# Raw Bass GRU over 512 steps: paired time steps, on-chip weight transposes and column reordering, three-part bfloat16 biases, five hand-synchronised engines

A Trainium2 kernel in raw Bass, reviewed for correctness before it was run.

## The reference

~~~python
import numpy as np
import jax
import jax.numpy as jnp
def _softmax(x, axis=-1):
    return jax.nn.softmax(x, axis=axis)
def _gelu(x):
    return jax.nn.gelu(x, approximate=True)
def _silu(x):
    return jax.nn.silu(x)
def _sigmoid(x):
    return jax.nn.sigmoid(x)
def _layernorm(x, axis=-1, eps=1e-05):
    m = jnp.mean(x, axis=axis, keepdims=True)
    v = jnp.var(x, axis=axis, keepdims=True)
    return (x - m) / jnp.sqrt(v + eps)
def _scatter_add(tgt, idx, src, axis=0):
    return tgt.at[idx].add(src)
def _segment_sum(src, seg, n):
    return jax.ops.segment_sum(src, seg, n)
kernel_name = 'mk_cond_resid_d1_seqx_r2_73e926'
def setup_inputs(seed: int=0):
    np.random.seed(seed)
    _w = jnp.asarray
    def _rec_inputs():
        import jax
        import jax.numpy as jnp
        _rk = jax.random.key(seed)
        x = 0.0001044 + 1 * jax.random.normal(jax.random.fold_in(_rk, 1), (16, 512, 512), jnp.float32)
        _lenS = 512 - jax.random.randint(jax.random.fold_in(_rk, 7), (16,), 0, max(1, 512 // 4) + 1, jnp.int32)
        _lenS2 = 512 - jax.random.randint(jax.random.fold_in(_rk, 8), (16,), 0, max(1, 512 // 4) + 1, jnp.int32)
        cond_1024 = 0.00141218 + 0.997886 * jax.random.normal(jax.random.fold_in(_rk, 11), (16, 512), jnp.float32)
        return (x, cond_1024)
    x, cond_1024 = _rec_inputs()
    def _L0_cond_setup():
        import jax, jax.numpy as jnp
        import numpy as np
        B, T, C = (64, 256, 512)
        key = jax.random.key(seed)
        ks = jax.random.split(key, 17)
        s_in = 1.0 / np.sqrt(C)
        def lin(kw, kb, fan_in):
            s = 1.0 / np.sqrt(fan_in)
            W = jax.random.uniform(kw, (C, fan_in), jnp.float32, -s, s)
            b = jax.random.uniform(kb, (C,), jnp.float32, -s, s)
            return (W, b)
        Wxz, bxz = lin(ks[0], ks[1], C)
        Whz, bhz = lin(ks[2], ks[3], C)
        Wxr, bxr = lin(ks[4], ks[5], C)
        Whr, bhr = lin(ks[6], ks[7], C)
        Wxh, bxh = lin(ks[8], ks[9], C)
        Whh, bhh = lin(ks[10], ks[11], C)
        Whq, bhq = lin(ks[12], ks[13], C)
        X = jax.random.normal(ks[14], (B, T, C), jnp.float32)
        h0 = jax.random.normal(ks[15], (B, C), jnp.float32)
        return {'X': X, 'h0': h0, 'Wxz': Wxz, 'bxz': bxz, 'Whz': Whz, 'bhz': bhz, 'Wxr': Wxr, 'bxr': bxr, 'Whr': Whr, 'bhr': bhr, 'Wxh': Wxh, 'bxh': bxh, 'Whh': Whh, 'bhh': bhh, 'Whq': Whq, 'bhq': bhq}
    _L0_cond_all = _L0_cond_setup()
    _L0_cond_in = {k: v for k, v in _L0_cond_all.items() if k in ('Wxz', 'bxz', 'Whz', 'bhz', 'Wxr', 'bxr', 'Whr', 'bhr', 'Wxh', 'bxh', 'Whh', 'bhh', 'Whq', 'bhq')}
    del _L0_cond_all
    return {'x': x, 'cond_1024': cond_1024, 'L0_cond_Wxz': _L0_cond_in['Wxz'], 'L0_cond_bxz': _L0_cond_in['bxz'], 'L0_cond_Whz': _L0_cond_in['Whz'], 'L0_cond_bhz': _L0_cond_in['bhz'], 'L0_cond_Wxr': _L0_cond_in['Wxr'], 'L0_cond_bxr': _L0_cond_in['bxr'], 'L0_cond_Whr': _L0_cond_in['Whr'], 'L0_cond_bhr': _L0_cond_in['bhr'], 'L0_cond_Wxh': _L0_cond_in['Wxh'], 'L0_cond_bxh': _L0_cond_in['bxh'], 'L0_cond_Whh': _L0_cond_in['Whh'], 'L0_cond_bhh': _L0_cond_in['bhh'], 'L0_cond_Whq': _L0_cond_in['Whq'], 'L0_cond_bhq': _L0_cond_in['bhq']}
def reference(x, cond_1024, L0_cond_Wxz, L0_cond_bxz, L0_cond_Whz, L0_cond_bhz, L0_cond_Wxr, L0_cond_bxr, L0_cond_Whr, L0_cond_bhr, L0_cond_Wxh, L0_cond_bxh, L0_cond_Whh, L0_cond_bhh, L0_cond_Whq, L0_cond_bhq):
    import jax
    import jax.numpy as jnp
    def _L0_cond_ref(X, h0, Wxz, bxz, Whz, bhz, Wxr, bxr, Whr, bhr, Wxh, bxh, Whh, bhh, Whq, bhq):
        import jax, jax.numpy as jnp
        import numpy as np
        B, T, C = (64, 256, 512)
        Xz = jnp.einsum('btc,hc->tbh', X, Wxz) + bxz
        Xr = jnp.einsum('btc,hc->tbh', X, Wxr) + bxr
        Xh = jnp.einsum('btc,hc->tbh', X, Wxh) + bxh
        def step(H, xs):
            xz, xr, xh = xs
            Z = jax.nn.sigmoid(xz + H @ Whz.T + bhz)
            R = jax.nn.sigmoid(xr + H @ Whr.T + bhr)
            H_tilda = jnp.tanh(xh + R * H @ Whh.T + bhh)
            H_new = Z * H + (1.0 - Z) * H_tilda
            Y = H_new @ Whq.T + bhq
            return (H_new, Y)
        _, Ys = jax.lax.scan(step, h0, (Xz, Xr, Xh))
        return jnp.transpose(Ys, (1, 0, 2))
    x = x + _L0_cond_ref(x, cond_1024, L0_cond_Wxz, L0_cond_bxz, L0_cond_Whz, L0_cond_bhz, L0_cond_Wxr, L0_cond_bxr, L0_cond_Whr, L0_cond_bhr, L0_cond_Wxh, L0_cond_bxh, L0_cond_Whh, L0_cond_bhh, L0_cond_Whq, L0_cond_bhq)
    return x
_drawn_inputs = setup_inputs
def setup_inputs(seed=0):
    import zlib
    import numpy as np
    out = dict(_drawn_inputs(seed))
    spreads = {}
    factors = {'cond_1024': 3.353,
     'L0_cond_bxz': 22.801,
     'L0_cond_Whz': 4.098,
     'L0_cond_bhz': 24.378,
     'L0_cond_Wxr': 8.0,
     'L0_cond_bxr': 200.0,
     'L0_cond_Whr': 8.0,
     'L0_cond_bhr': 200.0,
     'L0_cond_bxh': 4.701,
     'L0_cond_bhh': 4.614}
    for name, (base, spread) in spreads.items():
        noise = np.random.default_rng([zlib.crc32(name.encode()), seed]).standard_normal(out[name].shape)
        drawn = base * np.exp(spread * noise) if base else spread * noise
        out[name] = jnp.asarray(drawn.astype(out[name].dtype))
    for name, factor in factors.items():
        out[name] = (out[name] * factor).astype(out[name].dtype)
    return out
~~~

## The kernel

A first version; none has passed the check yet.

The kernel computes `x + GRU(x)` with the hidden state kept on chip in a channel-on-partition layout (channel `4p + m`), so that it serves directly as the stationary operand. Two time steps share a 32-row group, and the four 128-column output groups go to the four PSUM quadrants. Input projections for the next pair and the output projection of the previous pair fill the gaps of the recurrence. Matmuls stay in fp32, and each bias enters as three bfloat16 parts through a ones matmul that opens each accumulation group.

~~~python
from contextlib import ExitStack
import concourse.bass as bass
from concourse import mybir
F32 = mybir.dt.float32
BF16 = mybir.dt.bfloat16
ALU = mybir.AluOpType
ACT = mybir.ActivationFunctionType
P = 128
G = 4
Q = 32
BLOCK_PAIRS = 8
HALF = BLOCK_PAIRS // 2
R, Z, H = range(3)
X_UNITS = [(g, u) for g in (R, Z, H) for u in range(G + 1)]
Y_UNITS = [("y", u) for u in range(G + 1)]
def gru(nc, x, h0, w_x, b_x, w_h, b_h, w_q, b_q, out):
    batch, steps, chans = x.shape
    assert chans == G * P and 2 * batch == Q
    pairs = steps // 2
    blocks = pairs // BLOCK_PAIRS
    fill = Y_UNITS + X_UNITS
    gaps = [[fill[0:2], fill[2:10]], [fill[10:12], fill[12:20]]]
    with ExitStack() as ctx:
        def sb(name, shape, dt=F32):
            return ctx.enter_context(nc.sbuf_tensor(name, shape, dt))
        def sem(name):
            return ctx.enter_context(nc.semaphore(name))
        mats = [*w_x, *w_h, w_q]
        w_raw = sb("w_raw", [P, len(mats), G, chans])
        w_mov = sb("w_mov", [P, len(mats), G, chans])
        ident = sb("ident", [P, P])
        bias_raw = sb("bias_raw", [P, 4, chans])
        bias_rest = sb("bias_rest", [P, 4, chans])
        bias_part = sb("bias_part", [P, 3, 4, chans], BF16)
        bias_mov = sb("bias_mov", [P, 4, chans], BF16)
        ones = sb("ones", [P, Q], BF16)
        x_in = sb("x_in", [P, BLOCK_PAIRS, P])
        y_out = sb("y_out", [P, BLOCK_PAIRS, P])
        x_t = sb("x_t", [P, 4, G, Q])
        h0_in = sb("h0_in", [P, P])
        state = sb("state", [P, 16 + G * Q])
        reset_state = sb("reset_state", [P, 16 + G * Q])
        state_pair = sb("state_pair", [P, 2, G, 2, 16])
        pre_t = [sb(f"pre_t{g}", [P, G, 2, 16]) for g in range(3)]
        r_gate = sb("r_gate", [P, G, 16])
        z_gate = sb("z_gate", [P, G, 16])
        z_not = sb("z_not", [P, G, 16])
        cand = sb("cand", [P, G, 16])
        kept = sb("kept", [P, G, 16])
        fresh = sb("fresh", [P, G, 16])
        pre = [[ctx.enter_context(nc.psum_tensor(f"pre{g}{n}", [P, 512], F32)) for n in range(2)]
               for g in range(3)]
        y_ps = ctx.enter_context(nc.psum_tensor("y_ps", [P, 512], F32))
        spare = ctx.enter_context(nc.psum_tensor("spare", [P, 512], F32))
        banks = [pre[0][0], pre[0][1], pre[1][0], pre[1][1], pre[2][0], pre[2][1], y_ps, spare]
        zeroed = sem("zeroed")
        ident_ready = sem("ident_ready")
        w_loaded = [sem(f"w_loaded{m}") for m in range(len(mats))]
        bias_loaded = sem("bias_loaded")
        bias_step = sem("bias_step")
        bias_ready = sem("bias_ready")
        h0_loaded = sem("h0_loaded")
        w_turned = sem("w_turned")
        w_copied = [sem("w_copied_dve"), sem("w_copied_act")]
        x_loaded = [sem("x_loaded0"), sem("x_loaded1")]
        x_turned = sem("x_turned")
        pre_done = [sem("r_pre_done"), sem("z_pre_done"), sem("h_pre_done")]
        pre_turned = [sem("r_pre_turned"), sem("z_pre_turned"), sem("h_pre_turned")]
        r_ready = sem("r_ready")
        z_ready = sem("z_ready")
        z_not_ready = sem("z_not_ready")
        cand_ready = sem("cand_ready")
        reset_ready = sem("reset_ready")
        kept_ready = sem("kept_ready")
        fresh_ready = sem("fresh_ready")
        state_ready = sem("state_ready")
        pair_ready = sem("pair_ready")
        y_done = sem("y_done")
        y_added = sem("y_added")
        stored = [sem("stored0"), sem("stored1")]
        block = ctx.enter_context(nc.Block())
        def cols(t):
            return t[:, 16:16 + G * Q].rearrange("p (m c) -> p m c", m=G)[:, :, 0:16]
        def window(t, m, s):
            a = Q * m + 16 - 16 * s
            return t[:, a:a + Q]
        def by_block(t):
            return t.rearrange("p (i m) -> p m i", m=G)
        def w_copy(n):
            to, of = w_mov[:, n // G, n % G, :], banks[n % 8][:]
            if n // G < 6:
                to = to.rearrange("p (j m i) -> p j m i", j=G, m=G)
                of = of.rearrange("p (j i m) -> p j m i", j=G, m=G)
            return to, of
        x_v = x.rearrange("b (h q s) (j n) -> h s j b q n", q=HALF, s=2, j=G)
        out_v = out.rearrange("b (h q s) (j n) -> h s j b q n", q=HALF, s=2, j=G)
        @block.sync
        def _(sp):
            def load(half, i):
                for s in range(2):
                    for j in range(G):
                        p = Q * j + 16 * s
                        sp.dma_start(x_in[p:p + 16, half * HALF:(half + 1) * HALF, :],
                                     x_v[2 * i + half, s, j]).then_inc(x_loaded[half], 16)
            def store(half, i):
                for s in range(2):
                    for j in range(G):
                        p = Q * j + 16 * s
                        sp.dma_start(out_v[2 * i + half, s, j],
                                     y_out[p:p + 16, half * HALF:(half + 1) * HALF, :]
                                     ).then_inc(stored[half], 16)
            def turn(i, last):
                for half in range(2):
                    sp.wait_ge(y_added, i * BLOCK_PAIRS + (half + 1) * HALF)
                    store(half, i)
                    if not last:
                        load(half, i + 1)
            sp.wait_ge(zeroed, 1)
            for j in range(G):
                sp.dma_start(h0_in[Q * j:Q * j + 16, :], h0[:, P * j:P * (j + 1)]).then_inc(h0_loaded, 16)
            for a in range(3):
                for g in range(4):
                    if g < 3:
                        sp.dma_start(bias_raw[Q * a:Q * a + 1, g, :], b_x[g].rearrange("(a n) -> a n", a=1)
                                     ).then_inc(bias_loaded, 16)
                    sp.dma_start(bias_raw[Q * a + 1:Q * a + 2, g, :],
                                 (b_h[g] if g < 3 else b_q).rearrange("(a n) -> a n", a=1)
                                 ).then_inc(bias_loaded, 16)
            load(0, 0)
            load(1, 0)
            with sp.Fori(0, blocks - 1) as i:
                turn(i, last=False)
            turn(blocks - 1, last=True)
            for half in range(2):
                sp.wait_ge(stored[half], blocks * 8 * 16)
        @block.gpsimd
        def _(pool):
            nc.gpsimd.memset(h0_in[:], 0.0)
            nc.gpsimd.memset(bias_raw[:], 0.0).then_inc(zeroed, 1)
            nc.gpsimd.memset(ident[:], 0.0).then_inc(ident_ready, 1)
            pool.wait_ge(ident_ready, 1)
            nc.gpsimd.affine_select(out=ident[:], in_=ident[:], compare_op=ALU.not_equal, fill=1.0,
                                    base=0, pattern=[[-1, P]], channel_multiplier=1
                                    ).then_inc(ident_ready, 1)
            def turn(i, first):
                for k in range(BLOCK_PAIRS):
                    for s in range(2):
                        pool.wait_ge(state_ready, i * 2 * BLOCK_PAIRS + 2 * k + s + 2)
                        if s == 0 and not (first and k < 2):
                            pool.wait_ge(y_done, i * BLOCK_PAIRS + k - 1)
                        nc.gpsimd.tensor_copy(state_pair[:, k % 2, :, s, :], cols(state)
                                              ).then_inc(pair_ready, 1)
            turn(0, first=True)
            with pool.Fori(1, blocks) as i:
                turn(i, first=False)
        @block.tensor
        def _(pe):
            def unit(what, u, k, s_buf):
                if what == "y":
                    dst, bias, mat, stat = y_ps, 3, 6, state_pair[:, s_buf]
                else:
                    dst, bias, mat, stat = pre[what][k % 2], what, what, x_t[:, k % 4]
                for j in range(G):
                    o = dst[Q * j:Q * (j + 1), 0:P]
                    if u == 0:
                        mm = nc.tensor.matmul(o, ones[:], bias_mov[:, bias, P * j:P * (j + 1)],
                                              start=True, stop=False, skip_group_check=True)
                    else:
                        m = u - 1
                        st = stat[:, m].rearrange("p s b -> p (s b)") if what == "y" else stat[:, m, :]
                        mm = nc.tensor.matmul(o, st, w_mov[:, mat, m, P * j:P * (j + 1)],
                                              start=False, stop=(m == G - 1), skip_group_check=True)
                return mm
            def recur(g, src, k, s):
                for m in range(G):
                    for j in range(G):
                        mm = nc.tensor.matmul(pre[g][k % 2][Q * j:Q * (j + 1), 0:P], window(src, m, s),
                                              w_mov[:, 3 + g, m, P * j:P * (j + 1)], start=False,
                                              stop=(m == G - 1), skip_group_check=True)
                mm.then_inc(pre_done[g], 1)
            def run(units, i, k, first, last):
                for what, u in units:
                    if what == "y":
                        if first and k == 0:
                            continue
                        if u == 0:
                            pe.wait_ge(pair_ready, i * 2 * BLOCK_PAIRS + 2 * k)
                            if not (first and k == 1):
                                pe.wait_ge(y_added, i * BLOCK_PAIRS + k - 1)
                        mm = unit(what, u, k - 1, (k - 1) % 2)
                        if u == G:
                            mm.then_inc(y_done, 1)
                    else:
                        if last and k == BLOCK_PAIRS - 1:
                            continue
                        if what == R and u == 1:
                            pe.wait_ge(x_turned, i * BLOCK_PAIRS + k + 2)
                        unit(what, u, k + 1, None)
            def turn(i, first, last):
                for k in range(BLOCK_PAIRS):
                    for s in range(2):
                        t = i * 2 * BLOCK_PAIRS + 2 * k + s
                        pe.wait_ge(state_ready, t + 1)
                        recur(R, state, k, s)
                        recur(Z, state, k, s)
                        run(gaps[s][0], i, k, first, last)
                        pe.wait_ge(reset_ready, t + 1)
                        recur(H, reset_state, k, s)
                        run(gaps[s][1], i, k, first, last)
            pe.wait_ge(ident_ready, 2)
            for n in range(len(mats) * G):
                mat, m = divmod(n, G)
                if m == 0:
                    pe.wait_ge(w_loaded[mat], 16)
                if n >= 8:
                    pe.wait_ge(w_copied[n % 2], (n - 8) // 2 + 1)
                for j in range(G):
                    w = w_raw[:, mat, j, :].rearrange("p (c m) -> p m c", m=G)[:, m, :]
                    mm = nc.tensor.transpose(banks[n % 8][:, P * j:P * (j + 1)], w, ident[:])
                mm.then_inc(w_turned, 1)
            for e in range(2):
                pe.wait_ge(w_copied[e], len(mats) * G // 2)
            pe.wait_ge(bias_ready, 4)
            pe.wait_ge(x_turned, 1)
            for what, u in X_UNITS:
                unit(what, u, 0, None)
            turn(0, first=True, last=False)
            with pe.Fori(1, blocks - 1) as i:
                turn(i, first=False, last=False)
            turn(blocks - 1, first=False, last=True)
            pe.wait_ge(pair_ready, 2 * pairs)
            pe.wait_ge(y_added, pairs - 1)
            for what, u in Y_UNITS:
                mm = unit(what, u, BLOCK_PAIRS - 1, (BLOCK_PAIRS - 1) % 2)
            mm.then_inc(y_done, 1)
        @block.scalar
        def _(act):
            for m, w in enumerate(mats):
                act.dma_start(w_raw[:, m], w.rearrange("(j n) c -> n j c", j=G)).then_inc(w_loaded[m], 16)
            for n in range(1, len(mats) * G, 2):
                act.wait_ge(w_turned, n + 1)
                nc.scalar.copy(*w_copy(n)).then_inc(w_copied[1], 1)
            def turn(i):
                for k in range(BLOCK_PAIRS):
                    for s in range(2):
                        t = i * 2 * BLOCK_PAIRS + 2 * k + s
                        act.wait_ge(pre_turned[R], t + 1)
                        nc.scalar.activation(r_gate[:], pre_t[R][:, :, s, :], ACT.Sigmoid).then_inc(r_ready, 1)
                        act.wait_ge(pre_turned[Z], t + 1)
                        nc.scalar.activation(z_gate[:], pre_t[Z][:, :, s, :], ACT.Sigmoid).then_inc(z_ready, 1)
                        nc.scalar.activation(z_not[:], pre_t[Z][:, :, s, :], ACT.Sigmoid, scale=-1.0
                                             ).then_inc(z_not_ready, 1)
                        act.wait_ge(pre_turned[H], t + 1)
                        nc.scalar.activation(cand[:], pre_t[H][:, :, s, :], ACT.Tanh).then_inc(cand_ready, 1)
            with act.Fori(0, blocks) as i:
                turn(i)
        @block.vector
        def _(dve):
            nc.vector.memset(state[:], 0.0)
            nc.vector.memset(reset_state[:], 0.0)
            nc.vector.memset(ones[:], 1.0)
            nc.vector.memset(bias_mov[:], 0.0).then_inc(bias_ready, 1)
            dve.wait_ge(bias_loaded, 21 * 16)
            nc.vector.tensor_copy(bias_part[:, 0], bias_raw[:]).then_inc(bias_step, 1)
            dve.wait_ge(bias_step, 1)
            nc.vector.tensor_tensor(bias_rest[:], bias_raw[:], bias_part[:, 0], ALU.subtract).then_inc(bias_step, 1)
            dve.wait_ge(bias_step, 2)
            nc.vector.tensor_copy(bias_part[:, 1], bias_rest[:]).then_inc(bias_step, 1)
            dve.wait_ge(bias_step, 3)
            nc.vector.tensor_tensor(bias_part[:, 2], bias_rest[:], bias_part[:, 1], ALU.subtract).then_inc(bias_step, 1)
            dve.wait_ge(bias_step, 4)
            dve.wait_ge(bias_ready, 1)
            for a in range(3):
                nc.vector.tensor_copy(bias_mov[Q * a:Q * a + 2], bias_part[Q * a:Q * a + 2, a]
                                      ).then_inc(bias_ready, 1)
            for n in range(0, len(mats) * G, 2):
                dve.wait_ge(w_turned, n + 1)
                nc.vector.tensor_copy(*w_copy(n)).then_inc(w_copied[0], 1)
            dve.wait_ge(h0_loaded, G * 16)
            nc.vector.transpose(state[:, 16:16 + G * Q].rearrange("p (m c) -> p m c", m=G), by_block(h0_in[:])).then_inc(state_ready, 1)
            def x_turn(k):
                nc.vector.transpose(x_t[:, k % 4], by_block(x_in[:, k, :])
                                    ).then_inc(x_turned, 1)
            def pre_turn(g, k):
                nc.vector.transpose(pre_t[g][:].rearrange("p m s b -> p (m s b)"), pre[g][k % 2][:, 0:P]
                                    ).then_inc(pre_turned[g], 1)
            def y_add(n, k, need_store):
                dve.wait_ge(y_done, n + 1)
                if need_store is not None:
                    dve.wait_ge(stored[k // HALF], need_store)
                nc.vector.tensor_tensor(y_out[:, k, :], y_ps[:, 0:P], x_in[:, k, :], ALU.add
                                        ).then_inc(y_added, 1)
            def turn(i, first, last):
                for k in range(BLOCK_PAIRS):
                    for s in range(2):
                        t = i * 2 * BLOCK_PAIRS + 2 * k + s
                        dve.wait_ge(pre_done[R], t + 1)
                        pre_turn(R, k)
                        if s == 0 and not (last and k >= BLOCK_PAIRS - 2):
                            ahead = k + 2
                            if ahead % HALF == 0:
                                dve.wait_ge(x_loaded[(ahead // HALF) % 2],
                                            (i + ahead // BLOCK_PAIRS + 1) * 8 * 16)
                            x_turn(ahead % BLOCK_PAIRS)
                        dve.wait_ge(r_ready, t + 1)
                        dve.wait_ge(state_ready, t + 1)
                        nc.vector.tensor_tensor(cols(reset_state), r_gate[:], cols(state), ALU.mult
                                                ).then_inc(reset_ready, 1)
                        dve.wait_ge(pre_done[Z], t + 1)
                        pre_turn(Z, k)
                        dve.wait_ge(z_ready, t + 1)
                        nc.vector.tensor_tensor(kept[:], z_gate[:], cols(state), ALU.mult
                                                ).then_inc(kept_ready, 1)
                        if s == 1 and not (first and k == 0):
                            n = i * BLOCK_PAIRS + k - 1
                            need = i * 8 * 16 if not first and k > 0 and (k - 1) % HALF == 0 else None
                            y_add(n, (k - 1) % BLOCK_PAIRS, need)
                        dve.wait_ge(pre_done[H], t + 1)
                        pre_turn(H, k)
                        dve.wait_ge(cand_ready, t + 1)
                        dve.wait_ge(z_not_ready, t + 1)
                        nc.vector.tensor_tensor(fresh[:], z_not[:], cand[:], ALU.mult).then_inc(fresh_ready, 1)
                        dve.wait_ge(fresh_ready, t + 1)
                        dve.wait_ge(kept_ready, t + 1)
                        if not (first and k == 0 and s == 0):
                            dve.wait_ge(pair_ready, t)
                        nc.vector.tensor_tensor(cols(state), fresh[:], kept[:], ALU.add).then_inc(state_ready, 1)
            dve.wait_ge(x_loaded[0], 8 * 16)
            x_turn(0)
            x_turn(1)
            turn(0, first=True, last=False)
            with dve.Fori(1, blocks - 1) as i:
                turn(i, first=False, last=False)
            turn(blocks - 1, first=False, last=True)
            y_add(pairs - 1, BLOCK_PAIRS - 1, None)
_W = "L0_cond_"
_INS = ["x", "cond_1024"] + [_W + n for n in ("Wxr", "Wxz", "Wxh", "bxr", "bxz", "bxh", "Whr", "Whz", "Whh",
                                              "bhr", "bhz", "bhh", "Whq", "bhq")]
def kernel(**inputs):
    import numpy as _np
    import concourse.bacc as _bacc
    from concourse import mybir as _mybir
    from concourse.bass_utils import run_bass_kernel_spmd as _run
    nc = _bacc.Bacc("TRN2", target_bir_lowering=False, num_devices=1)
    arrays, a = {}, {}
    for name in _INS:
        v = _np.ascontiguousarray(inputs[name])
        arrays[f"in_{name}"] = v
        a[name] = nc.dram_tensor(f"in_{name}", v.shape, _mybir.dt.from_np(v.dtype), kind="ExternalInput").ap()
    shape = inputs["x"].shape
    out = nc.dram_tensor("out", shape, _mybir.dt.float32, kind="ExternalOutput").ap()
    def of(kind):
        return [a[f"{_W}{kind}{g}"] for g in "rzh"]
    gru(nc, a["x"], a["cond_1024"], of("Wx"), of("bx"), of("Wh"), of("bh"), a[_W + "Whq"], a[_W + "bhq"], out)
    r = _run(nc, [arrays], core_ids=[0])
    return r.results[0]["out"]
~~~

## The check

The check is the build for the chip, then a run in the instruction-level simulator with its race detector on. The run must end, and the outputs must be finite and agree with the reference within bounds. The ways it can end:

A. it passes
B. a data race: two accesses to the same memory (SBUF, PSUM or DRAM) that nothing orders, a PSUM bank conflict among them
C. a semaphore race: a wait that different increments can meet, or an increment or clear that is not ordered with a wait and can change what the wait sees
D. deadlock or hang: instructions wait on each other for ever, whether the build finds the cycle, the simulator stops, or the run times out
E. NaN or inf turns up in an output or on the way
F. wrong values: finite, but they differ from the reference by more than the check allows
G. a read of memory that was never written or still holds another tile's data, or an access out of bounds
H. the build refuses the kernel: no space, an operand or instruction that the hardware rules do not allow, or a check of the builder such as low-precision accumulation
I. the chip stops the program with an error

## The review, before the run

**Layouts.**
- `x_turn` and the `h0_in` transpose read `by_block` views (`"p (i m) -> p m i"`). They give `x_t[32j+i, m, c]` and `state[32j+i, m, c]` for channel `128j + 4i + m`, which is `4p + m`.
- The weight transposes select `"p (c m) -> p m c"` at `m`, so contraction row `p` of block `m` is also channel `4p + m`. These match.
- `pre_turn` transposes plain 32-column blocks: `pre[32j+c, 32m+i]` goes to `pre_t[32j+i, m, c]`. The Trainium skill's VectorE page describes this as independently transposed 32×32 blocks.
- PSUM column `32m+i` of group `j` must therefore hold hidden unit `128j + 4i + m`. For the six gate matrices `w_copy` arranges this, writing `(j m i)` from `(j i m)`. `w_q` keeps natural order, as `y_add` needs.

**Bias columns, the place that deserves the least trust.** The same PSUM columns receive `bias_mov[:, bias, P * j:P * (j + 1)]`.
- `bias_raw` is loaded in natural order (`"(a n) -> a n"`). The `bias_part` splits keep that order, and so does `tensor_copy(bias_mov[Q * a:Q * a + 2], bias_part[Q * a:Q * a + 2, a])`. No `(j i m)` to `(j m i)` step exists anywhere on this path.
- Column `32m+i` therefore gets `b[128j+32m+i]`, while the weights there belong to `128j+4i+m`. With j=0, m=1, i=0, unit 1 receives the bias of unit 32.
- Within a group the two agree only where 31m = 3i: m=0,i=0 and m=3,i=31. That is 2 of 128 columns, for all of r, z and h.
- The y bias is correct, because `w_q` is not reordered.
- The size is not small. Each r bias is uniform to about 0.044·200 ≈ 8.8, and the z biases reach about 1. Many reset gates saturate the wrong way, and the update gates shift at every step. The result stays finite and is wrong from the first step.

**Bias values.** The high, middle and low parts sit in rows 0/1, 32/33 and 64/65, and the other rows are zero. The fp32 sum is sound. `bias_loaded` gets 3·7 = 21 DMAs, matching `21 * 16`. `bias_ready` reaches 4.

**Weight phase.** There are 28 groups of four transposes over 8 banks. A bank is reused after `w_copied[n % 2] >= (n - 8) // 2 + 1`, which is exactly the copy of n−8. Both copiers reach 14 before the first gate matmul.

**PSUM groups.** `u == 0` uses `start=True` per quadrant, and everything later uses `start=False`. The skill's PSUM page says the clear covers a bank × written quadrants, so the four groups in a bank are independent. Pair k+1 fills bank `(k+1)%2`, which DVE last read before the `state_ready` count PE has already waited for.

**State.** The windows for s=0 and s=1 hit 16 data and 16 zero columns. DVE overwrites `state` only after `pre_done[Z]` and `pair_ready >= t`. `reset_state` is protected by the previous `pre_done[H]`.

**state_pair and y_ps.** Pool waits `y_done >= i*8 + k - 1`, so pair k−2 has been read. PE waits `y_added >= i*8 + k - 1`, so the bank has been drained. At k=0 of a later block, buffer `(-1)%2 = 1` is pair 7's buffer.

**x_in, x_t and y_out.** Reload follows the `y_added` count of that half. The look-ahead waits at k=2 and k=6 ask for (i+1)·128 and (i+2)·128. `x_t` has four slots, and a slot's last reader is three pairs old. `y_out` waits for `stored >= i*128` at k=1 and k=5.

**Gate buffers.** DVE waits for `r_ready`, `z_ready`, `z_not_ready` and `cand_ready` before the next transpose into each `pre_t`.

**End of run.** `y_added` reaches 256 and each `stored` 4096. No wait cycle was found.

**Initialisation and space.** `h0_in`, `bias_raw` and the zero pads are memset, and `x_in` covers all 128 partitions. SBUF use is about 160 KiB per partition, and all 8 PSUM banks are used. The remaining build risk is the 3-D operands of `nc.vector.transpose` and fp32 matmuls at nonzero column tiles.

Chances: A 1%, B 3%, C 1%, D 2%, E 1%, F 86%, G 1%, H 4%, I 1%.

Forecast: F.

## The result

The version gave wrong values.

~~~text
output 0 (16, 512, 512): relative error 1.570e-01 (under 2e-2 is asked for); farthest at (8, 18, 224): -1.0940380096435547 for 1.0564404726028442
~~~

## The repair

A later version passed the same check. Against the failing version:

~~~diff
--- before.py
+++ after.py
@@ -142,17 +142,6 @@
             nc.gpsimd.affine_select(out=ident[:], in_=ident[:], compare_op=ALU.not_equal, fill=1.0,
                                     base=0, pattern=[[-1, P]], channel_multiplier=1
                                     ).then_inc(ident_ready, 1)
-            def turn(i, first):
-                for k in range(BLOCK_PAIRS):
-                    for s in range(2):
-                        pool.wait_ge(state_ready, i * 2 * BLOCK_PAIRS + 2 * k + s + 2)
-                        if s == 0 and not (first and k < 2):
-                            pool.wait_ge(y_done, i * BLOCK_PAIRS + k - 1)
-                        nc.gpsimd.tensor_copy(state_pair[:, k % 2, :, s, :], cols(state)
-                                              ).then_inc(pair_ready, 1)
-            turn(0, first=True)
-            with pool.Fori(1, blocks) as i:
-                turn(i, first=False)
         @block.tensor
         def _(pe):
             def unit(what, u, k, s_buf):
@@ -220,7 +209,7 @@
                 mm.then_inc(w_turned, 1)
             for e in range(2):
                 pe.wait_ge(w_copied[e], len(mats) * G // 2)
-            pe.wait_ge(bias_ready, 4)
+            pe.wait_ge(bias_ready, 1 + 3 * 4)
             pe.wait_ge(x_turned, 1)
             for what, u in X_UNITS:
                 unit(what, u, 0, None)
@@ -240,7 +229,7 @@
             for n in range(1, len(mats) * G, 2):
                 act.wait_ge(w_turned, n + 1)
                 nc.scalar.copy(*w_copy(n)).then_inc(w_copied[1], 1)
-            def turn(i):
+            def turn(i, first):
                 for k in range(BLOCK_PAIRS):
                     for s in range(2):
                         t = i * 2 * BLOCK_PAIRS + 2 * k + s
@@ -252,8 +241,13 @@
                                              ).then_inc(z_not_ready, 1)
                         act.wait_ge(pre_turned[H], t + 1)
                         nc.scalar.activation(cand[:], pre_t[H][:, :, s, :], ACT.Tanh).then_inc(cand_ready, 1)
-            with act.Fori(0, blocks) as i:
-                turn(i)
+                        if s == 0 and not (first and k < 2):
+                            act.wait_ge(y_done, i * BLOCK_PAIRS + k - 1)
+                        act.wait_ge(state_ready, t + 2)
+                        nc.scalar.copy(state_pair[:, k % 2, :, s, :], cols(state)).then_inc(pair_ready, 1)
+            turn(0, first=True)
+            with act.Fori(1, blocks) as i:
+                turn(i, first=False)
         @block.vector
         def _(dve):
             nc.vector.memset(state[:], 0.0)
@@ -271,8 +265,13 @@
             dve.wait_ge(bias_step, 4)
             dve.wait_ge(bias_ready, 1)
             for a in range(3):
-                nc.vector.tensor_copy(bias_mov[Q * a:Q * a + 2], bias_part[Q * a:Q * a + 2, a]
-                                      ).then_inc(bias_ready, 1)
+                rows = slice(Q * a, Q * a + 2)
+                for g in range(3):
+                    nc.vector.tensor_copy(
+                        bias_mov[rows, g].rearrange("p (j m i) -> p j m i", j=G, m=G),
+                        bias_part[rows, a, g].rearrange("p (j i m) -> p j m i", j=G, m=G)
+                    ).then_inc(bias_ready, 1)
+                nc.vector.tensor_copy(bias_mov[rows, 3], bias_part[rows, a, 3]).then_inc(bias_ready, 1)
             for n in range(0, len(mats) * G, 2):
                 dve.wait_ge(w_turned, n + 1)
                 nc.vector.tensor_copy(*w_copy(n)).then_inc(w_copied[0], 1)
~~~

## Which parts matter

Each of these was run through the same check:

- only the part of the repair at lines 145 to 155 (from `def turn(i, first):`) of the failing version: deadlocked ("DeadlockException: Deadlock detected! / simulate(): machine quiescent with 47 timeline(s) still parked — deadlock: /   core 0 I-4976: parked on SemWait { wait: SyncWait { sync_type: semaphore, id: 122, ant_name: Some("r_pre_turned"), wait_mode: sem_ge_reg, wait_value: None, wait_reg: Some("Activation_tmp_4973") }, receive_overhead_ns: 8 }")
- only the part of the repair at lines 223 to 223 (from `pe.wait_ge(bias_ready, 4)`) of the failing version: deadlocked ("DeadlockException: Deadlock detected! / simulate(): machine quiescent with 15 timeline(s) still parked — deadlock: /   core 0 I-309: parked on SemWait { wait: SyncWait { sync_type: semaphore, id: 132, ant_name: Some("state_ready"), wait_mode: sem_ge_imm, wait_value: Some(2), wait_reg: None }, receive_overhead_ns: 35 }")
- only the part of the repair at lines 274 to 275 (from `nc.vector.tensor_copy(bias_mov[Q * a:Q * a + 2], bias_part[Q * a:Q * a`) of the failing version: passed the check

## Why

**The fault.** The gate weights were put into a new column order and the gate biases were not.

`pre_turn` transposes plain 32-column blocks of `pre[g][k % 2][:, 0:P]`. For the result to land on the state's layout, column `32m+i` of group `j` must belong to hidden unit `128j + 4i + m`.

`w_copy` arranges that for the six gate matrices (`if n // G < 6:`), reading `"p (j i m) -> p j m i"` and writing `"p (j m i) -> p j m i"`.

The bias that opens each group is `bias_mov[:, bias, P * j:P * (j + 1)]`. It was loaded in natural order and split in natural order. It was then copied whole by `nc.vector.tensor_copy(bias_mov[Q * a:Q * a + 2], bias_part[Q * a:Q * a + 2, a]`. Column `32m+i` therefore received `b[128j + 32m + i]`.

The two indices agree where `31m = 3i`, which holds at `m=0, i=0` and `m=3, i=31` only. So 126 of every 128 units got another unit's bias in r, z and h. Unit 1 got the bias of unit 32.

**From there to the message.** The biases are uniform to 1/√512 ≈ 0.044 before scaling. The factors make each of the two r biases up to about 8.8, each z bias about 1.0 to 1.1, and each h bias about 0.2. Sums of that size, put on the wrong gates, move sigmoid and tanh results but keep them finite.

The state goes wrong, and `Whq` spreads the error over all outputs. The output bias is right, because `w_q` keeps natural order. The final add uses the correct `x`, so the residual part of the output is untouched. The check saw a relative error of 1.570e-01.

**What cures it.** The hunk at lines 274 to 275 copies each gate bias through the same two rearranges that `w_copy` uses, and leaves bias 3 in natural order. Run alone, it passed. It changes the values that enter PSUM, so it removes the fault and does not merely quiet the check.

**The other hunks.**
- `pe.wait_ge(bias_ready, 1 + 3 * 4)` follows the new count: one memset and twelve copies. Alone it deadlocks. Only 4 increments exist in that variant, so PE stops before its first gate matmul. `state_ready` then stays at 1 from the `h0_in` transpose, and the wait for 2 in the message is the GpSimd loop's first.
- With the bias hunk alone, PE still waits for only 4 of 13. That passed, and PE also waits for all 14 of `w_copied[0]`. Those increments come from DVE copies that stand after the bias copies. The larger wait states the order directly.
- Removing the GpSimd `turn` alone deadlocks, because nothing increments `pair_ready` any more. By count, DVE stops at `dve.wait_ge(pair_ready, t)` with t=1. ACT, ahead in its loop, then parks on `r_pre_turned`, the wait that the message names.
- Moving the `state_pair` copy to ACT has nothing to do with the wrong values. It was not run alone.

**Not settled.** No run shows why the farthest element is (8, 18, 224), how much of the error each gate's bias contributes, or what the move to ACT gains.

## On a chip

Yes. The bias values stand in the wrong columns of `bias_mov` before any matmul reads them, so a chip would compute the same wrong gates and, as neither the build nor the simulator reported anything illegal, would be expected to raise no error. This rests on the code's index arithmetic; no run on a chip is shown.

## The review in hindsight

The review was right in both cause and letter. The deciding step was carrying one index through every operand that meets in the same PSUM column. It first derived that column `32m+i` must hold unit `128j + 4i + m`. It then followed the bias path and found that "No `(j i m)` to `(j m i)` step exists anywhere on this path."

Solving `31m = 3i` showed that only 2 of 128 columns agree, and the input factors showed that the misplaced values are large. The run of the bias hunk alone, which passed, confirms that this was the only fault the check saw.

The review also cleared the GpSimd copy into `state_pair` and its `y_done` and `pair_ready` waits. The same run supports that, because it passed with the GpSimd loop unchanged. The transpose operands and fp32 column tiles it listed as a build risk also built and ran.

"Many reset gates saturate the wrong way" is an estimate from the bias range, and no run shows gate values.

## What to carry to other kernels

When a kernel reorders the columns of a weight matrix, write down which channel each output column stands for and check every other operand added into that column against it, biases included. Solve the index equation instead of looking at one entry, because the first and last columns may agree, as they do here. When a repair splits one copy into several, recount the increments against every wait on that semaphore. The changed wait without its copies deadlocked here.
